# A change to a kernel

A Trainium2 kernel in raw Bass. Each change is traced through the code before it is run; then its result is given, and at the end why.

## The inputs

From the reference program:

~~~python
kernel_name = 'mk_prb_d2_jaxref_r8_49e8df'
~~~

The reference program's inputs, by name, type and shape:

~~~text
L0_attn_x: float32 [16, 256, 128]
L0_attn_Wqkv: float32 [384, 128]
L0_attn_Wout: float32 [128, 128]
L0_ffn_wg: float32 [128, 8]
L0_ffn_W: float32 [8, 128, 128]
L0_ffn_b: float32 [8, 128]
L1_attn_Wqkv: float32 [384, 128]
L1_attn_bqkv: float32 [384]
L1_attn_Wout: float32 [128, 128]
L1_attn_bout: float32 [128]
L1_attn_Wgate: float32 [128, 128]
L1_attn_bgate: float32 [128]
L1_attn_pos_bias: float32 [38, 16]
L1_ffn_gate_w: float32 [128, 8]
L1_ffn_gate_b: float32 [8]
L1_ffn_w1: float32 [8, 128, 512]
L1_ffn_b1: float32 [8, 512]
L1_ffn_w2: float32 [8, 512, 128]
L1_ffn_b2: float32 [8, 128]
L1_ffn_ws1: float32 [128, 512]
L1_ffn_bs1: float32 [512]
L1_ffn_ws2: float32 [512, 128]
L1_ffn_bs2: float32 [128]
~~~

## The kernel

This version passes the check below. Parts that the changes do not touch are left out, as marked.

~~~python
from contextlib import ExitStack
import concourse.bass as bass
from concourse import mybir
F32 = mybir.dt.float32
BF16 = mybir.dt.bfloat16
I32 = mybir.dt.int32
ALU = mybir.AluOpType
ACT = mybir.ActivationFunctionType
AX = mybir.AxisListType
P = 128
B, T, D = 16, 256, 128
H, DK = 16, 8
# ... lines 13 to 15 left out
SC = ST * P
# ... lines 17 to 20 left out
HROWS = 48
# ... lines 22 to 25 left out
BLK = 64
NB = T // BLK
PAIRS = H // 2
# ... lines 29 to 32 left out
PAIR_BLOCKS = ((0, 0), (1, T), (3, 2 * T - BLK))
RANK_BLOCKS = ((3, 0), (2, T), (0, 2 * T - BLK))
# ... lines 35 to 37 left out
LINE = T + BLK
HID = 512
HC = HID // P
SLOTS = 2 * P
BLOCKS = 2 * B * T // SLOTS + E
# ... lines 43 to 47 left out
def build(nc, x, wqkv0, wout0, wg0, w_exp0, b_exp0, wqkv1, bqkv1, wout1, bout1, wgate1, bgate1, pos_bias,
          gate_w, gate_b, w1, b1, w2, b2, ws1, bs1, ws2, bs2, out):
    scr_q = nc.dram_tensor("scr_q", (2, P, PAIRS * SC), BF16, kind="Internal").ap()
    scr_k = nc.dram_tensor("scr_k", (2, P, PAIRS * SC), BF16, kind="Internal").ap()
# ... lines 52 to 56 left out
    with ctx:
        def sb(name, shape, dt=F32):
            return ctx.enter_context(nc.sbuf_tensor(name, shape, dt))
        def sem(name):
            return ctx.enter_context(nc.semaphore(name))
# ... lines 62 to 66 left out
        two_ident = sb("two_ident", [P, BLK], BF16)
# ... lines 68 to 78 left out
        TW = PAIRS * T
        tables = sb("tables", [P, 4 * TW])
        key_table = tables[:, 0:TW].rearrange("p (a c) -> p a c", a=PAIRS)
        query_parts = tables[:, TW:2 * TW].bitcast(BF16).rearrange("p (h a c) -> p h a c", h=2, a=PAIRS)
        turned_key = tables[:, TW:2 * TW].rearrange("p (a c) -> p a c", a=PAIRS)
        turned_query = tables[:, 2 * TW:3 * TW].rearrange("p (a c) -> p a c", a=PAIRS)
# ... lines 85 to 89 left out
                block_bufs[name, u] = tables[:, at:at + width]
                at += width
        picked = tables[:, 0:2 * NT * D].rearrange("p (t k d) -> p t k d", k=2, d=D)
        ws1_sb = sb("ws1_sb", [P, HID])
        ws2_sb = sb("ws2_sb", [P, HC, D])
        pbT = sb("pbT", [H, len(OFFSETS)])
        lines = tables[0:H, 0:2 * LINE].rearrange("h (a c) -> h a c", a=2)
        slot0 = sb("slot0", [P, E])
        steps16 = sb("steps16", [P, B * T // SLOTS])
        numbers = sb("numbers", [P, BLOCKS])
        filled = sb("filled", [P, E])
        totals_last = sb("totals_last", [P, E])
        n_blocks = sb("n_blocks", [P, E])
        ends = [sb(f"ends{i}", [P, E]) for i in range(2)]
        block_e = sb("block_e", [P, BLOCKS])
        block_at = sb("block_at", [P, BLOCKS], I32)
        slots_at = sb("slots_at", [P, 2, NT], I32)
        slot0_of = sb("slot0_of", [P, E])
        token = sb("token", [P, NT])
        kept = sb("kept", [P, NT])
        gate0 = sb("gate0", [P, NT])
        slots0_at = sb("slots0_at", [P, NT], I32)
        slots0_from = sb("slots0_from", [P, NT], I32)
        xstat = sb("xstat", [P, SC])
        wraw = xstat[:].rearrange("p (c n) -> p c n", c=4)
        comb = sb("comb", [P, NT + ST, E])
        comb_s = sb("comb_s", [P, ST, E])
        combT = sb("combT", [4 * E + 2, P])
        acc = [sb(f"acc{i}", [P, ST, D]) for i in range(2)]
        spare = acc[0][:].rearrange("p t d -> p (t d)")
        passed = spare[:, 0:BLOCKS * E].rearrange("p (b e) -> p b e", e=E)
        many = spare[:, BLOCKS * E:BLOCKS * E + E * (B * T // SLOTS)].rearrange("p (e n) -> p e n", e=E)
        routes = sb("routes", [P, 3 * NT * E])
        rt = [routes[:, i * NT * E:(i + 1) * NT * E].rearrange("p (t e) -> p t e", e=E) for i in range(3)]
        rt += [xstat[:, i * NT * E:(i + 1) * NT * E].rearrange("p (t e) -> p t e", e=E) for i in range(2)]
        wraw1 = routes[:, 0:5 * P].rearrange("p (c n) -> p c n", c=5)
        rs = [sb(f"rs{i}", [P, NT]) for i in range(4)]
        eg = [sb(f"eg{u}", [P, SC]) for u in range(3)]
        brow = eg[0][0:E * HC + HC + 4, 0:P]
        unused = sb("unused", [P, 9])
        granules = sb("granules", [P, UNITS * 16])
        smax = sb("smax", [P, NB, PAIRS])
        mrest = sb("mrest", [P, NB, PAIRS])
        mparts = sb("mparts", [P, NB, 3, PAIRS], BF16)
        mT = sb("mT", [3 * PAIRS, 2, T], BF16)
        wT0 = sb("wT0", [P, 4, P])
        wv0 = sb("wv0", [P, P + E])
        stats = sb("stats", [P, NT, 6])
        moments = sb("moments", [P, NT, 2])
        var_eps = sb("var_eps", [P, NT])
        minus_half = sb("minus_half", [P, NT])
        rstd0 = sb("rstd0", [P, NT])
        newton = sb("newton", [P, NT])
        rstd = sb("rstd", [P, NT])
        shift = sb("shift", [P, NT])
        XNT = sb("XNT", [P, NS * SC])
        parts = {}
        for w in "qk":
            parts[w] = sb(f"{w}_parts", [P, 3, SC], BF16)
        rest = {w: sb(f"{w}_rest", [P, SC]) for w in "qk"}
        qs = [sb(f"qs{u}", [P, PAIRS, SC], BF16) for u in range(2)]
        ks = [sb(f"ks{u}", [P, PAIRS, SC], BF16) for u in range(2)]
        vals = [sb(f"vals{u}", [P, NB, PAIRS, VW]) for u in range(VB)]
        wide_all = sb("wide_all", [P, UNITS * 1024])
        wide = [wide_all[:, a:b] for a, b in ((0, HC * SLOTS), (HC * SLOTS, 2 * HC * SLOTS), (2 * HC * SLOTS, 2 * HC * SLOTS + HC * SC))]
        probs = [wide_all[:, i * 1024:(i + 1) * 1024] for i in range(UNITS)]
        heads_T = sb("heads_T", [P, 2, T // 32, 32])
        rden = sb("rden", [P, T // 32, 2, 2])
        divided = sb("divided", [P, T // 32, 2, 2, DK])
        ungated = heads_T[:, 0].rearrange("p q r -> p (q r)")
        heads = sb("heads", [P, T])
        psS = [ctx.enter_context(nc.psum_tensor(f"psS{i}", [P, 2, 512], F32)) for i in range(2)]
        psN = [ctx.enter_context(nc.psum_tensor(f"psN{i}", [P, 512], F32)) for i in range(2)]
        psA = ctx.enter_context(nc.psum_tensor("psA", [P, 512], F32))
        psB = ctx.enter_context(nc.psum_tensor("psB", [P, 512], F32))
        x_first, x_second, x_rest, x_last = sem("x_first"), sem("x_second"), sem("x_rest"), sem("x_last")
        w_in, wt_ps, wt_done, consts = sem("w_in"), sem("wt_ps"), sem("wt_done"), sem("consts")
        stat_done, mom_done, var_done, pow_done = sem("stat_done"), sem("mom_done"), sem("var_done"), sem("pow_done")
        newt, xn_done, xn_turned, xnT_done = sem("newt"), sem("xn_done"), sem("xn_turned"), sem("xnT_done")
# ... lines 169 to 175 stand in the diff
        rden_done, heads_done, out_ps, x_done = sem("rden_done"), sem("heads_done"), sem("out_ps"), sem("x_done")
        stored = [sem("stored0"), sem("stored1")]
        masks_done, ones_done = sem("masks_done"), sem("ones_done")
        late_in, later_in, wt1_ps, wt1_done = sem("late_in"), sem("later_in"), sem("wt1_ps"), sem("wt1_done")
        lines_done, lines_in = sem("lines_done"), sem("lines_in")
        key_table_in, query_table_in, pos_in = sem("key_table_in"), sem("query_table_in"), sem("pos_in")
        key_done, query_high, query_low = sem("key_done"), sem("query_high"), sem("query_low")
        cap_done, m_in = sem("cap_done"), sem("m_in")
        routing, loc_ps, route_exp, comb_done = sem("routing"), sem("loc_ps"), sem("route_exp"), sem("comb_done")
        counts_out = sem("counts_out")
        comb_s_done, combT_ps, combT_done = sem("comb_s_done"), sem("combT_ps"), sem("combT_done")
        bias_ps = sem("bias_ps")
        gate_ps, gate_read, eg_out = sem("gate_ps"), sem("gate_read"), sem("eg_out")
        ranked, maxed, neg_done, negT_ps, negT_done = sem("ranked"), sem("maxed"), sem("neg_done"), sem("negT_ps"), sem("negT_done")
        neg_step, lined, bias_added = sem("neg_step"), sem("lined"), sem("bias_added")
        combined, bias_step = sem("combined"), sem("bias_step")
        ONEHOT_AT, SHIFTED_AT, PLACED_AT, BOTH_AT, SECOND_AT, PLACED1_AT = 6, 7, 16, 38, 39, 46
        WT1 = 5
        LATE, LATER = 11, 16
        biased = sem("biased")
        slots_done, table_done = sem("slots_done"), sem("table_done")
        spare_in, slots_in = sem("spare_in"), sem("slots_in")
        x_in, w2_in, y_stored, picked_in = ([sem(f"{n}{u}") for u in range(2)] for n in ("x_in", "w2_in", "y_stored", "picked_in"))
        xb_turned, xb_done, b1_done, hidb_ps = sem("xb_turned"), sem("xb_done"), sem("b1_done"), sem("hidb_ps")
        gelub_done, yb_ps, yb_done, summed = sem("gelub_done"), sem("yb_ps"), sem("yb_done"), sem("summed")
        first_added = sem("first_added")
        slots0_done, slots0_in, b0_in = sem("slots0_done"), sem("slots0_in"), sem("b0_in")
        x0_in = [sem(f"x0_in{u}") for u in range(2)]
        y0_stored = [sem(f"y0_stored{u}") for u in range(2)]
        x0_turned, x0_done, y0_ps, y0_done = sem("x0_turned"), sem("x0_done"), sem("y0_ps"), sem("y0_done")
        logits_ps, normal_at = sem("logits_ps"), sem("normal_at")
        streamed = sem("streamed")
        yg_in = [sem(f"yg_in{u}") for u in range(2)]
        hid_ps, gelu_done, y_ps, y_used = sem("hid_ps"), sem("gelu_done"), sem("y_ps"), sem("y_used")
        block = ctx.enter_context(nc.Block())
        def steps(body, base=0):
            for s in range(base, base + NS):
                body(s, s == base, s == base + NS - 1)
        def weighed_by(n, i):
            return 3 * n + (1, 1, 2, 2, 3)[i]
        def rank_bank(unit):
            return psN[1] if unit % 3 == 2 else psS[0][:, unit % 3]
        def pair_of(i, w):
            return i // 2 + 4 * (i % 2) + 2 * w
        def normal_T(step, start=0, width=SC):
            return XNT[:, step % NS * SC + start:step % NS * SC + start + width]
        def backward(t):
            return bass.AP(tensor=t.tensor, offset=t.offset + T - 1, ap=[t.ap[0], [T, PAIRS], [-1, T]])
        def group_of(step):
            if step >= NS:
                return len(GROUPS) + step - NS
            return [step in group for group in GROUPS].index(True)
        def group_tiles(step):
            steps_of = range(step - NS, step - NS + 1) if step >= NS else GROUPS[group_of(step)]
            return slice(steps_of[0] * ST, (steps_of[-1] + 1) * ST)
        def normal_tile(step, t):
            return XN[:, step % NS * ST + t, :]
        def spread_over(t, pattern):
            return bass.AP(tensor=t[:].tensor, offset=t[:].offset, ap=pattern)
        x0 = [acc[u][:].rearrange("p t d -> p (t d)") for u in range(2)]
        x0T = [eg[1 + u][:] for u in range(2)]
        y0 = [tables[:, 3 * TW + u * CAP:3 * TW + (u + 1) * CAP] for u in range(2)]
        x_tiles = x.rearrange("b (t p) d -> p (b t) d", p=P)
        @block.sync
        def _(sp):
            sp.dma_start(X[:, 0:ST, :], x_tiles[:, 0:ST, :]).then_inc(x_first, 16)
            sp.dma_start(pbT[:], pos_bias.rearrange("o h -> h o"), allow_slow_non_contiguous=True).then_inc(pos_in, 16)
            sp.dma_start(wraw[:, 0:3, :], wqkv0.rearrange("(c p) d -> p c d", p=P)).then_inc(w_in, 16)
            sp.dma_start(wraw[:, 3, :], wout0).then_inc(w_in, 16)
            sp.dma_start(wv0[:, P:P + E], wg0).then_inc(w_in, 16)
            sp.dma_start(X[:, ST:2 * ST, :], x_tiles[:, ST:2 * ST, :]).then_inc(x_second, 16)
            sp.dma_start(X[:, 2 * ST:4 * ST, :], x_tiles[:, 2 * ST:4 * ST, :]).then_inc(x_rest, 16)
            layer = [0]
            def late(dst, src):
                sp.dma_start(dst, src).then_inc(late_in, 16)
            def later(dst, src):
                sp.dma_start(dst, src).then_inc(later_in, 16)
            late(wraw1[:, 0:3, :], wqkv1.rearrange("(c p) d -> p c d", p=P))
            late(wraw1[:, 3, :], wout1)
            late(wraw1[:, 4, :], wgate1)
            for i in range(2):
                late(acc[i][:], w_exp0[4 * i:4 * i + 4].rearrange("e f h -> f e h"))
            late(brow[0:E * HC, :], b1.rearrange("e (c p) -> (e c) p", p=P))
            late(brow[E * HC:E * HC + HC, :], bs1.rearrange("(c p) -> c p", p=P))
            for c in range(2):
                sp.dma_start(brow[E * HC + HC + c:E * HC + HC + c + 1, :].rearrange("c (a d n) -> c a d n", a=2, d=DK),
                             bqkv1[c * P:(c + 1) * P].rearrange("(c n a d) -> c a d n", c=1, n=PAIRS, a=2),
                             allow_slow_non_contiguous=True).then_inc(late_in, 16)
            late(brow[E * HC + HC + 2:E * HC + HC + 3, :], bgate1.rearrange("(c p) -> c p", p=P))
            late(brow[E * HC + HC + 3:E * HC + HC + 4, :], bqkv1[2 * P:3 * P].rearrange("(c p) -> c p", p=P))
            x_rows = x.rearrange("b t d -> (b t) d")
            def fill_slots(first, rows):
                sp.dma_start(x_slots[first:first + rows, :].rearrange("(p a) d -> p (a d)", p=P),
                             x_rows[0:rows, :].rearrange("(p a) d -> p (a d)", p=P)).then_inc(spare_in, 16)
            fill_slots(0, B * T // 2)
            def spread(step):
                for n, i in ((0, 0), (1, 0), (0, 1), (0, 2), (1, 1), (1, 2)):
                    w, scr, done = "qk"[n], (scr_q, scr_k)[n], (hi_done, mid_done, lo_done)[i]
                    sp.wait_ge(done, 2 * step + n + 1)
                    first, copies, stride = PLACES[w][i]
                    for h2 in range(2):
                        sp.dma_start(bass.AP(tensor=scr.tensor,
                                             offset=scr.offset + (P * (step % 2) + BLK * h2 + DK * first) * PAIRS * SC,
                                             ap=[[SC, BLK], [DK * stride * PAIRS * SC, copies], [1, SC]]),
                                     bass.AP(tensor=parts[w][:].tensor,
                                             offset=parts[w][BLK * h2:BLK * (h2 + 1), i, :].offset,
                                             ap=[[3 * SC, BLK], [0, copies], [1, SC]])).then_inc(scratch_in, 16)
                sp.wait_ge(scratch_in, 192 * (step + 1))
            def load(step):
                if step >= 2:
# ... lines 286 to 291 stand in the diff
                        sp.dma_start(to[step % 2][rows].rearrange("r a t -> r (a t)"), scr[step % 2, rows, :]).then_inc(qk_in[step % 2], 16)
            def load_maxima(m):
                sp.wait_ge(negT_done, m + 1)
                n = m + B
                for h2 in range(2):
                    at = BLK * h2 + HROWS
                    sp.dma_start(qs[n // 2 % 2][at:at + 3, :, n % 2 * T:(n % 2 + 1) * T], mT[:, h2, :]).then_inc(m_in, 16)
            def load_table(to, a, heads_at, done):
                for u, h2 in enumerate(heads_at):
                    sp.dma_start(to[BLK * u:BLK * (u + 1)],
                                 bass.AP(tensor=scr_line.tensor, offset=scr_line.offset + (a * H + h2) * LINE,
                                         ap=[[1, BLK], [2 * LINE, PAIRS], [1, T]])).then_inc(done, 16)
            spread(0)
            load(0)
            sp.dma_start(X[:, 4 * ST:NT, :], x_tiles[:, 4 * ST:NT, :]).then_inc(x_last, 16)
            spread(1)
            load(1)
            sp.wait_ge(lines_done, 1)
            sp.dma_start(scr_line.rearrange("a h c -> h a c"), lines).then_inc(lines_in, 16)
            sp.dma_start(b0_all, b_exp0.rearrange("(a e) d -> a (e d)", a=1).to_broadcast([P, E * D])).then_inc(b0_in, 16)
            later(bias_g[:], gate_b.rearrange("(a n) -> a n", a=1).to_broadcast([P, E]))
            later(wv1[:, P:P + E], gate_w)
            later(ws1_sb[:], ws1)
            later(ws2_sb[:], ws2.rearrange("(c p) n -> p c n", p=P))
            for t in range(ST):
                later(bdiag1[E * t:E * (t + 1), t, :], b2)
                later(bdiag1[4 * E:4 * E + 1, t, :], bs2.rearrange("(a n) -> a n", a=1))
                later(bdiag1[4 * E + 1:4 * E + 2, t, :], bout1.rearrange("(a n) -> a n", a=1))
            def body(s, first, last):
                if s + 2 < NS:
                    spread(s + 2)
                if s + 2 < NS:
                    load(s + 2)
                if s == 0:
                    sp.wait_ge(lines_in, 16)
                    load_table(turned_key, 0, (0, 1), key_table_in)
                    load_table(turned_query, 1, (0, 0), query_table_in)
                    fill_slots(B * T // 2, B * T // 2)
                if s == 1:
                    sp.wait_ge(query_low, 1)
                    load_table(turned_query, 1, (1, 1), query_table_in)
            steps(body)
            layer[0] = 1
            spread(NS)
            load(NS)
            spread(NS + 1)
            load(NS + 1)
            load_maxima(0)
            def body1(s, first, last):
                n = 2 * s
                if s + 2 < 2 * NS:
                    spread(s + 2)
                load_maxima(n + 1 - B)
                if not last:
                    load_maxima(n + 2 - B)
                if s + 2 < 2 * NS:
                    load(s + 2)
                rows = (BLOCKS * SLOTS - B * T) // 2
                if s - NS < 2:
                    fill_slots(B * T + (s - NS) * rows, rows)
            steps(body1, NS)
            def load_block(j, u):
                e = sp.value_load(block_at[0:1, bass.ds(j, 1)], min_val=0, max_val=E - 1)
                if not (isinstance(j, int) and j < 2):
                    sp.wait_ge(hidb_ps, HC * (j - 1))
                sp.dma_start(block_bufs["x", u].rearrange("p (a d) -> p a d", a=2),
                             x_slots[bass.ds(j * SLOTS, SLOTS), :].rearrange("(a p) d -> p a d", p=P)).then_inc(x_in[u], 16)
                sp.dma_start(block_bufs["w1", u], w1[bass.ds(e, 1)].rearrange("a p n -> (a p) n")).then_inc(x_in[u], 16)
            def load_second(j, u):
                e = sp.value_load(block_at[0:1, bass.ds(j, 1)], min_val=0, max_val=E - 1)
                if not (isinstance(j, int) and j < 2):
                    sp.wait_ge(yb_ps, j - 1)
                sp.dma_start(block_bufs["w2", u].rearrange("p (c n) -> p c n", c=HC),
                             w2[bass.ds(e, 1)].rearrange("a (c p) n -> p (a c) n", p=P)).then_inc(w2_in[u], 16)
            def store_block(j, u):
                sp.wait_ge(yb_done, j + 1)
                sp.dma_start(y_slots[bass.ds(j * SLOTS, SLOTS), :].rearrange("(a p) d -> p a d", p=P),
                             block_bufs["y", u].rearrange("p (a d) -> p a d", a=2)).then_inc(y_stored[u], 16)
            sp.wait_ge(table_done, 1)
# ... lines 371 to 396 left out
        def _(pool):
# ... lines 398 to 426 left out
            def constant_rows(u):
                return pool.memset(ks[u][:].rearrange("p a t -> p (a t)").bitcast(F32), TWO_ONES)
# ... lines 429 to 444 left out
            def lower_query_table(h2):
                pool.wait_ge(query_high, h2 + 1)
                pool.wait_ge(lo_done, (8, 2 * NS)[h2])
                low_half = query_parts[BLK:P, h2]
                pool.tensor_tensor(low_half, backward(turned_query[BLK:P]), low_half, ALU.subtract).then_inc(query_low, 1)
# ... lines 450 to 479 left out
            def body(s, first, last):
# ... lines 481 to 483 left out
                elif s + 2 < NS and s not in (2, 3, 4):
# ... lines 485 to 549 left out
        def _(dve):
# ... lines 551 to 588 left out
            def clip(n, i):
                dve.wait_ge(exp_done, UNITS * n + i + 1)
                if i == 4:
                    to = probs[i].rearrange("p (a c) -> p a c", a=8)
                    top = bass.AP(tensor=cap[:].tensor, offset=cap[:].offset, ap=[[2 * T, P], [0, 8], [1, P]])
                else:
                    to = probs[i].rearrange("p (a c) -> p a c", a=2)
                    top = bass.AP(tensor=cap[:].tensor, offset=cap[:].offset, ap=[[2 * T, P], [0, 2], [1, 2 * T]])
                dve.scalar_tensor_tensor(out=to, in0=to, scalar=CLIP_LO, in1=top, op0=ALU.max, op1=ALU.min).then_inc(clipped, 1)
# ... lines 598 to 635 left out
            for u in range(VB):
                for h2 in range(2):
                    rows = slice(BLK * h2, BLK * (h2 + 1))
                    for h in range(2):
                        dve.memset(vals[u][rows, :, :, 2 * DK + h:2 * DK + h + 1], float(h == h2))
            dve.wait_ge(masks_done, 1)
            for h2 in range(2):
                rows = slice(BLK * h2, BLK * (h2 + 1))
                last = dve.tensor_copy(two_ident[rows, :], ident[rows, rows])
# ... lines 645 to 653 left out
            here, back = BLK - 1, T - 1
# ... lines 655 to 662 left out
            for h2 in range(2):
                rows = slice(BLK * h2, BLK * (h2 + 1))
                for _, at in PAIR_BLOCKS:
                    last = dve.tensor_copy(cap[rows, at:at + BLK], triangle[rows, rows])
# ... lines 667 to 811 left out
            def add_bias(n, i):
                dve.wait_ge(scored, UNITS * n + i + 1)
                dve.wait_ge(weighed, weighed_by(n - 1, i))
                if i == 4:
                    to = probs[i].rearrange("p (h g c) -> p h g c", h=2, g=4)
                    ps = psS[1][:].rearrange("p h (g c) -> p h g c", g=4)
                    table = key_table[:, :, 0:P].rearrange("p (g h) c -> p h g c", h=2)
                    last = [dve.tensor_tensor(to[:, h], ps[:, h], table[:, h], ALU.add) for h in range(2)][-1]
                else:
                    to = probs[i].rearrange("p (w c) -> p w c", w=2)
                    for b, at in PAIR_BLOCKS:
                        width = T - BLK * b
                        p0 = pair_of(i, 0)
                        last = dve.tensor_tensor(to[:, :, at:at + width], psS[1][:, :, at:at + width],
                                                 key_table[:, p0:p0 + 3:2, 0:width], ALU.add)
                last.then_inc(biased, 1)
            def maxima(m, i):
                for w in range(2):
                    unit = 2 * (UNITS * m + i) + w
                    dve.wait_ge(ranked, unit + 1)
                    dve.tensor_reduce(out=granules[:, 16 * i + 8 * w:16 * i + 8 * (w + 1)],
                                      in_=rank_bank(unit).rearrange("p (g c) -> p g c", c=BLK), axis=AX.X, op=ALU.max).then_inc(maxed, 1)
# ... lines 834 to 1022 left out
            def combine(s, pair, u):
# ... lines 1024 to 1026 left out
                for k in range(2):
                    for t in range(ST):
# ... lines 1029 to 1032 left out
                        done = dve.scalar_tensor_tensor(out=acc[u][:, t, :],
# ... lines 1034 to 1052 left out
        def _(act):
            act.wait_ge(wt_ps, 1)
            for c in range(2):
                act.activation(wT0[:, c, :].rearrange("p (a d n) -> p n a d", a=2, d=DK),
                               psA[:, c * P:(c + 1) * P].rearrange("p (n a d) -> p n a d", n=PAIRS, a=2), ACT.Copy)
# ... lines 1058 to 1060 left out
            act.activation(wv0[:, 0:P].rearrange("p (a n d) -> p a n d", a=2, n=PAIRS),
                           wT0[:, 2, :].rearrange("p (n a d) -> p a n d", a=2, n=PAIRS), ACT.Copy).then_inc(wt_done, 1)
# ... lines 1063 to 1072 left out
            def project(step, first):
                if not first:
                    act.wait_ge(scratch_in, 192 * step)
# ... lines 1076 to 1085 left out
            def values_out(step):
                for u, ps in enumerate((psB, psA) if layer[0] else (psA, psB)):
# ... lines 1088 to 1093 left out
                    for h2 in range(2):
                        rows = slice(BLK * h2, BLK * (h2 + 1))
                        at = vals[n % VB][rows, :, :, DK * h2:DK * (h2 + 1)]
                        last = act.activation(at, ps[rows, 0:T].rearrange("p (b a d) -> p b a d", b=NB, d=DK), ACT.Copy)
# ... lines 1098 to 1122 left out
            for c in range(2):
                act.activation(wT1[:, c, :].rearrange("p (a d n) -> p n a d", a=2, d=DK),
                               psA[:, c * P:(c + 1) * P].rearrange("p (n a d) -> p n a d", n=PAIRS, a=2), ACT.Copy,
# ... lines 1126 to 1128 left out
            act.activation(wv1[:, 0:P].rearrange("p (a n d) -> p a n d", a=2, n=PAIRS),
                           psA[:, 2 * P:3 * P].rearrange("p (n a d) -> p a n d", a=2, n=PAIRS), ACT.Copy).then_inc(wt1_done, 1)
# ... lines 1131 to 1215 left out
            def maxima_out(m):
# ... lines 1217 to 1220 left out
                act.activation(mT[:].rearrange("r h (b i) -> r h b i", b=NB),
                               ps[0:3 * PAIRS, :].rearrange("r (b h i) -> r h b i", b=NB, h=2), ACT.Copy).then_inc(negT_done, 1)
# ... lines 1223 to 1270 left out
                for c in range(HC):
                    act.wait_ge(hid_ps, HC * s + c + 1)
                    act.activation(wide[2][:, c * SC:(c + 1) * SC], psS[c // 2][:, c % 2, :], ACT.Gelu,
                                   bias=bcol[:, E * HC + c:E * HC + c + 1]).then_inc(gelu_done, 1)
                    if c == 1:
                        combT_out(s)
            def blocks(j, u):
                act.wait_ge(b1_done, j + 1)
                if not (isinstance(j, int) and j < 2):
                    act.wait_ge(yb_ps, j - 1)
                for c in range(HC):
                    act.wait_ge(hidb_ps, HC * j + 2 * (c // 2) + 2)
                    act.activation(wide[u][:, c * SLOTS:(c + 1) * SLOTS], psS[u][:, c // 2, c % 2 * SLOTS:(c % 2 + 1) * SLOTS],
                                   ACT.Gelu, bias=block_bufs["b1", u][:, c:c + 1]).then_inc(gelub_done, 1)
            shared(0)
            for j in range(2):
                blocks(j, j)
            with act.Fori(1, BLOCKS // 2) as i:
                for u in range(2):
                    blocks(2 * i + u, u)
            with act.Fori(FRONT, NS) as s:
                shared(s)
        @block.tensor
        def _(pe):
            pe.wait_ge(masks_done, 1)
            pe.wait_ge(w_in, 48)
            for c in range(4):
                last = pe.transpose(psA[:, c * P:(c + 1) * P], wraw[:, c, :], ident[:])
            last.then_inc(wt_ps, 1)
            def turn(step):
                pe.wait_ge(xn_done, step + 1)
                for t in range(ST):
                    last = pe.transpose(psA[:, t * P:(t + 1) * P], normal_tile(step, t), ident[:])
                last.then_inc(xn_turned, 1)
            def project(step):
                pe.wait_ge(xnT_done, step + 1)
                w = wT1 if layer[0] else wT0
                pe.matmul(psA[:], w[:, 0, :], normal_T(step), start=True, stop=True).then_inc(q_ps, 1)
                pe.matmul(psB[:], w[:, 1, :], normal_T(step), start=True, stop=True).then_inc(k_ps, 1)
            def value_product(step, u, ps, wv):
                for b in range(NB):
                    for h2 in range(2):
                        at = u * T + b * BLK
                        last = pe.matmul(ps[BLK * h2:BLK * (h2 + 1), b * BLK:(b + 1) * BLK], normal_T(step, at, BLK),
                                         wv[:, h2 * BLK:(h2 + 1) * BLK], start=(b == 0), stop=True, skip_group_check=True)
                last.then_inc(v_ps, 1)
            def logits(wv):
                for r, ps in enumerate((psA, psB)):
                    for g in range(4):
                        at = r * NT // 2 * P + 32 * g
                        last = pe.matmul(ps[32 * g:32 * g + E, :], wv[:, P:P + E],
                                         bass.AP(tensor=XNT[:].tensor, offset=XNT[:, at:at + 1].offset,
                                                 ap=[[NS * SC, P], [P, NT // 2], [1, 32]]), start=True, stop=True, skip_group_check=True)
                last.then_inc(logits_ps, 1)
            def values(step):
                for u, ps in ((0, psA), (1, psB)):
                    pe.wait_ge(rest_done, 2 * min(step + (step > 0), NS - 1) + u + 1)
                    if u and step > 1:
                        pe.wait_ge(x_done, 2 * step - 2)
                    value_product(step, u, ps, wv0)
            def values_read(n):
                pe.wait_ge(v_out, n)
            def score_unit(n, i, ps, rows, done):
                qb, kb, t0 = qs[n // 2 % 2], ks[n // 2 % 2], n % 2 * T
                cells = []
                if i < 4:
                    for b, at in PAIR_BLOCKS:
                        cells += [(w, pair_of(i, w), b, at) for w in range(2)]
                else:
                    cells += [(p % 2, p, 2, p // 2 * P) for p in range(PAIRS)]
                begun = set()
                for w, p, b, at in cells:
                    width = T - BLK * b
                    for h2 in range(2):
                        r = BLK * h2
                        last = pe.matmul(ps[r:r + BLK, w, at:at + width], kb[r:r + rows, p, t0 + BLK * b:t0 + BLK * (b + 1)],
                                         qb[r:r + rows, p, t0 + BLK * b:t0 + T], start=(w not in begun), stop=True, skip_group_check=True)
                    begun.add(w)
                if done is not None:
# ... lines 1350 to 1356 stand in the diff
                score_unit(n, i, psS[c % 2], HROWS, scored)
            def weigh(n, k):
                u = 0 if layer[0] else n % 2
                if layer[0]:
                    pe.wait_ge(exp_done, UNITS * n + (2, 4, 5)[k])
                else:
                    pe.wait_ge(clipped, UNITS * n + (2, 4, 5)[k])
                if k == 0:
                    pe.wait_ge(v_out, n + 1)
                    if layer[0]:
                        pe.wait_ge(heads_turned, n)
                    elif n >= 2:
                        pe.wait_ge(heads_turned, n - 1)
                if k < 2:
                    cells = [(b, at, k, [(k + 2 * g, 2 * k + g // 2, g % 2) for g in range(4)]) for b, at in PAIR_BLOCKS]
                else:
                    cells = [(2, None, j, [(2 * g + j, 4, j) for g in range(4)]) for j in range(2)]
                for b, at, a, group in cells:
                    width = T - BLK * b
                    to = a * T + BLK * b
                    for g, (p, i, w) in enumerate(group):
                        from_ = w * 2 * T + (p // 2 * P if at is None else at)
                        last = pe.matmul(psN[u][VW * g:VW * (g + 1), to:to + width], vals[n % VB][:, b, p, :],
                                         probs[i][:, from_:from_ + width], start=(k == 0 and b == 0), stop=(k == 2),
                                         skip_group_check=True)
                last.then_inc(weighed, 1)
            def out_project(u, n):
                pe.wait_ge(heads_done, n + 1)
                ps = psB if u else psA
                for t in range(2):
                    last = pe.matmul(ps[:, t * D:(t + 1) * D], heads[:, t * P:(t + 1) * P], (wT1 if layer[0] else wT0)[:, 3, :],
                                     start=True, stop=True)
                last.then_inc(out_ps, 1)
            layer = [0]
            pe.wait_ge(wt_done, 2)
            turn(0)
            project(0)
            values(0)
            values_read(1)
            turn(1)
            values_read(2)
            pe.wait_ge(late_in, 16 * LATE)
            pe.wait_ge(xnT_done, 2)
            for e in range(4):
                last = pe.transpose(psA[:, e * P:(e + 1) * P], acc[0][:, e, :], ident[:])
            last.then_inc(wt1_ps, 1)
            for e in range(4):
                last = pe.transpose(psB[:, e * P:(e + 1) * P], acc[1][:, e, :], ident[:])
            last.then_inc(wt1_ps, 1)
            pe.wait_ge(wt1_done, 1)
            for c in range(4):
                last = pe.transpose(psA[:, c * P:(c + 1) * P], wraw1[:, c, :], ident[:])
            last.then_inc(wt1_ps, 1)
            pe.wait_ge(wt1_done, 2)
            pe.transpose(psB[:, 0:P], wraw1[:, 4, :], ident[:])
            nb = E * HC + HC + 4
            pe.transpose(psB[:, P:P + nb], brow, ident[0:nb, 0:nb]).then_inc(wt1_ps, 1)
            pe.wait_ge(wt1_done, WT1)
            project(1)
            pe.wait_ge(rest_done, 3)
            turn(2)
            pe.wait_ge(ones_done, 1)
            pe.wait_ge(masks_done, 3)
            def count_tokens(chosen):
                flat = chosen.rearrange("p t e -> p (t e)")
                pe.matmul(psB[:, 0:NT * E], upper[:], flat, start=True, stop=True)
                pe.matmul(psB[:, NT * E:2 * NT * E], ones_sq[:], flat, start=True, stop=True).then_inc(loc_ps, 1)
            def turn_expert(e):
                ps = psA if e % 4 < 2 else psB
                pe.wait_ge(x0_in[e % 2], 16 * (e // 2 + 1))
                for t in range(ST):
                    last = pe.transpose(ps[:, t * P:(t + 1) * P], x0[e % 2][:, t * D:(t + 1) * D], ident[:])
                last.then_inc(x0_turned, 1)
            def expert(e):
                ps = psN[e % 4 < 2]
                pe.wait_ge(x0_done, e + 1)
                for t in range(ST):
                    last = pe.matmul(ps[:, t * D:(t + 1) * D], x0T[e % 2][:, t * P:(t + 1) * P], w0T[:, e, :],
                                     start=True, stop=True)
# ... lines 1436 to 1462 left out
                if s == 1:
                    pe.wait_ge(xnT_done, 6)
                    turn(6)
                if experts:
                    turn_expert(e)
                score(n, 3)
                if s == 1:
                    pe.wait_ge(xnT_done, 7)
                    turn(7)
                if e > 0:
                    pe.wait_ge(y0_done, e)
                weigh(n, 0)
                if s + 2 < NS:
                    if s == 0:
                        pe.wait_ge(xnT_done, 4)
                    if s == 1:
                        pe.wait_ge(xnT_done, 8)
                    if s == 2:
                        pe.wait_ge(counts_out, 1)
                    if experts:
                        pe.wait_ge(x0_done, e + 1)
                    project(s + 2)
                score(n, 4)
                if n:
                    pe.wait_ge(rest_done, 2 * min(s + 2, NS - 1) + 2)
                    out_project(1, n - 1)
                if experts:
                    pe.wait_ge(heads_done, n)
                    expert(e)
                    pe.wait_ge(rest_done, 2 * min(s + 2, NS - 1) + 1)
                    turn_expert(e + 1)
                score(n + 1, 0)
                weigh(n, 1)
                score(n + 1, 1)
                if experts:
                    pe.wait_ge(y0_done, e + 1)
                    expert(e + 1)
                weigh(n, 2)
                score(n + 1, 2)
                if not last:
                    if experts:
                        pe.wait_ge(x0_done, e + 2)
                    values(s + 1)
                score(n + 1, 3)
                if experts:
                    pe.wait_ge(y0_done, e + 2)
                weigh(n + 1, 0)
                if not last:
                    values_read(n + 4)
                if s == 0:
                    turn(4)
                if s == 1:
                    logits(wv0)
                if experts:
                    pe.wait_ge(x_done, n)
                    turn_expert(e + 2)
                score(n + 1, 4)
                if s == 0:
                    pe.wait_ge(xnT_done, 5)
                if s == 1:
                    pe.wait_ge(logits_out, 1)
                out_project(0, n)
                if experts:
                    pe.wait_ge(heads_done, n + 1)
                    expert(e + 2)
                    turn_expert(e + 3)
            steps(body)
            weigh(B - 1, 1)
            weigh(B - 1, 2)
            layer[0] = 1
            def score1(n, i):
                c = UNITS * n + i
                if i == 0:
                    pe.wait_ge(m_in, 32 * (n - B + 1))
                if c == UNITS * B:
                    pe.wait_ge(exp_done, c)
                else:
                    pe.wait_ge(biased, c - UNITS * B)
                score_unit(n, i, psS[1], HROWS + 3, scored)
            def rank(m, i):
                n = m + B
                if i == 0:
                    pe.wait_ge(qk_in[n // 2 % 2], 64 * (n // 4 + 1))
                if m == 0 and i == 0:
                    pe.wait_ge(exp_done, UNITS * B)
                    pe.wait_ge(query_low, 2)
                qb, kb, t0 = qs[n // 2 % 2], ks[n // 2 % 2], n % 2 * T
                for w in range(2):
                    unit = 2 * (UNITS * m + i) + w
                    bank = rank_bank(unit)
                    if unit >= 3:
                        pe.wait_ge(maxed, unit - 2)
                    if unit == 2:
                        pe.wait_ge(heads_turned, B)
                    if i < 4:
                        cells = [(pair_of(i, w), b, at) for b, at in RANK_BLOCKS]
                    else:
                        cells = [(p, 1, p // 2 * P) for p in range(w, PAIRS, 2)]
                    for c, (p, b, at) in enumerate(cells):
                        width = BLK * (b + 1)
                        for h2 in range(2):
                            r = BLK * h2
                            pe.matmul(bank[r:r + BLK, at:at + width], qb[r:r + HROWS, p, t0 + BLK * b:t0 + BLK * (b + 1)],
                                      kb[r:r + HROWS, p, t0:t0 + width], start=(c == 0), stop=True, skip_group_check=True)
                    if i < 4:
                        for p, b, at in cells:
                            width = BLK * (b + 1)
                            for h2 in range(2):
                                last = pe.matmul(bank[BLK * h2:BLK * (h2 + 1), at:at + width], two_ident[:],
                                                 query_parts[:, h2, p, T - width:T], start=False, stop=True, skip_group_check=True)
                    else:
                        for h2 in range(2):
                            last = pe.matmul(bank[BLK * h2:BLK * (h2 + 1), :], two_ident[:],
                                             query_parts[:, h2, w:PAIRS:2, P:T], start=False, stop=True, skip_group_check=True)
                    last.then_inc(ranked, 1)
            def turn_maxima(m):
                pe.wait_ge(neg_done, m + 1)
                n = m + B
                if m:
                    pe.wait_ge(negT_done, m)
                ps = psB if m % 2 == 0 else psA
                values_read(min(n + 2 + n % 2, TOTAL))
                pe.wait_ge(x_done, n - 2)
                for b in range(NB):
                    last = pe.matmul(ps[0:3 * PAIRS, b * P:(b + 1) * P], mparts[:, b].rearrange("p k a -> p (k a)"), ident16[:],
                                     start=True, stop=True)
                last.then_inc(negT_ps, 1)
            def turn_weights(n):
                pe.wait_ge(comb_s_done, n + 1)
                pe.transpose(psA[0:4 * E, 0:P], comb_s[:].rearrange("p t e -> p (t e)"), ident[:]).then_inc(combT_ps, 1)
            def bias_product(n):
                pe.wait_ge(combT_done, n + 1)
                pe.matmul(psA[:], combT[:], bdiag1[:].rearrange("k t d -> k (t d)"), start=True, stop=True).then_inc(bias_ps, 1)
            def gate(step):
                pe.matmul(psA[:], wT1[:, 4, :], normal_T(step), start=True, stop=True).then_inc(gate_ps, 1)
            def values1(step):
                for u, ps in ((0, psB), (1, psA)):
                    if u == 0:
                        pe.wait_ge(rest_done, 2 * min(step + (step > NS), 2 * NS - 1) + 2)
                    else:
                        pe.wait_ge(rest_done, 2 * min(step + (step > NS), 2 * NS - 1) + 1)
                    value_product(step, u, ps, wv1)
            pe.wait_ge(wt1_done, WT1)
            pe.wait_ge(later_in, 16 * LATER)
            pe.wait_ge(x_done, B - 1)
            turn(NS)
            pe.wait_ge(xnT_done, NS + 1)
            gate(NS)
            pe.wait_ge(gate_read, 1)
            project(NS)
            layer[0] = 0
            pe.wait_ge(rest_done, 2 * NS + 2)
            out_project(1, B - 1)
            layer[0] = 1
            pe.wait_ge(x_done, B)
            values1(NS)
            values_read(B + 2)
            turn(NS + 1)
            project(NS + 1)
            pe.wait_ge(rest_done, 2 * NS + 4)
            for i in range(UNITS):
                rank(0, i)
            turn_maxima(0)
            def body1(s, first, last):
                n = 2 * s
# ... lines 1628 to 1788 left out
~~~

## The check

Each version is built for the chip and then run in the instruction-level simulator with its race detector on. The run must end, and the outputs must be finite and agree with the reference within bounds. A version can fail by a data race, a semaphore race, a deadlock, NaN or inf, wrong values, a read of memory that it has not written, or a refusal by the build. The simulator fills memory that was never written with NaN and refuses most reads of bytes that still belong to an earlier tile. The race detector takes semaphore waits and drains, with what follows from them, as order. Queue order serves between TensorE's matmuls and transposes, except in the row-tile case below; on another engine it does not order a compute instruction's write after an earlier compute instruction's read, whatever the distance. It also counts as data races, when nothing orders them, two engines on one PSUM bank and 32-partition quadrant, reads included; two matmuls from different row tiles of one tiling mode into one bank and quadrant; and two Pool instructions in which different Q7 cores both read or both write the same 16 partitions, the cores being counted from each operand's start partition. A wait on an engine's compute instruction covers its earlier compute instructions. Most reads of SBUF or PSUM bytes last written under another tensor's name are refused, padding included.

## Change 1, to the kernel above

~~~diff
--- before.py
+++ after.py
@@ -169,7 +169,7 @@
         q_ps, k_ps, v_ps = sem("q_ps"), sem("k_ps"), sem("v_ps")
         hi_done, rest_done, mid_done, lo_done = sem("hi_done"), sem("rest_done"), sem("mid_done"), sem("lo_done")
         v_out, logits_out = sem("v_out"), sem("logits_out")
-        scratch_in = sem("scratch_in")
+        scratch_in, first_in = sem("scratch_in"), sem("first_in")
         qk_in = [sem(f"qk_in{u}") for u in range(2)]
         scored, exp_done, clipped, weighed = sem("scored"), sem("exp_done"), sem("clipped"), sem("weighed")
         heads_turned, divided_done, ungated_done = sem("heads_turned"), sem("divided_done"), sem("ungated_done")
@@ -286,6 +286,15 @@
                     sp.wait_ge(scored, 2 * UNITS * (step - 1))
                 else:
                     sp.wait_ge(consts, 5)
+                if step == 0:
+                    for u in range(2):
+                        cols = slice(u * T, (u + 1) * T)
+                        for scr, to in ((scr_q, qs), (scr_k, ks)):
+                            for h2 in range(2):
+                                rows = slice(BLK * h2, BLK * h2 + HROWS)
+                                sp.dma_start(to[0][rows, :, cols], scr[0, rows, :].rearrange("r (a t) -> r a t", a=PAIRS)[:, :, cols])\
+                                    .then_inc(qk_in[0] if u else first_in, 16)
+                    return
                 for scr, to in ((scr_q, qs), (scr_k, ks)):
                     for h2 in range(2):
                         rows = slice(BLK * h2, BLK * h2 + HROWS)
@@ -1350,7 +1359,9 @@
                     last.then_inc(done, 1)
             def score(n, i):
                 c = UNITS * n + i
-                if i == 0:
+                if i == 0 and n == 0:
+                    pe.wait_ge(first_in, 64)
+                elif i == 0:
                     pe.wait_ge(qk_in[n // 2 % 2], 64 * (n // 4 + 1))
                 if c >= 2:
                     pe.wait_ge(exp_done, c - 1)
~~~

### Trace

1. The hunks in order.
 - Hunk 1 adds one semaphore, `first_in`.
 - Hunk 2 gives `load(0)` its own body. It issues eight DMAs instead of four, split by token columns `cols` (0:256, then 256:512). Sources are `scr_q[0]` and `scr_k[0]`; destinations are `qs[0]` and `ks[0]`, rows 0:48 and 64:112. The u=0 four increment `first_in`, the u=1 four increment `qk_in[0]`, then it returns.
 - Hunk 3 makes `score(0, 0)` wait for `first_in` at 64 instead of `qk_in[0]` at 64.

2. Shapes. A step holds two batches, since `t0 = n % 2 * T` is 0 or 256 and `values` uses `u * T`. So SC is 512 and ST is 4. The source row has PAIRS*SC = 8*512 elements. It is viewed as `r (a t)` with a=8, so t=512, and `[:, :, cols]` is 48 x 8 x 256. The destination `to[0][rows, :, cols]` is also 48 x 8 x 256. The last dim is contiguous with 512-byte runs, both sides are bf16, and the SBUF partition is dim 0 only. These operands are legal for a DMA on the sync queue. Two `cols` values and both row ranges together cover what the old four DMAs covered.

3. Counts on the new semaphore. There are four u=0 DMAs (two tensors times two h2), each adding 16, so `first_in` ends at 64. `pe.wait_ge(first_in, 64)` needs all of them. No other printed line increments it. It can be neither passed early nor starved.

4. Counts on `qk_in[0]`. Step 0 adds 4*16 = 64 from u=1. `load(2)` adds 64 for 128, `load(4)` gives 192. At n=1, i=0, the `elif` waits for 64*(1//4+1) = 64 on `qk_in[0]`. At n=4 it is 128. In the second layer, n=16 gives 64*5 = 320, the fifth load on that parity (steps 0, 2, 4, 6, 8). The totals are unchanged.
 Can `load(2)` feed the wait for 64 at n=1? `load(2)` is behind `sp.wait_ge(scored, 2 * UNITS * (step - 1))`, which is 10 with five units per batch. That needs batch 1's units scored, all after that PE wait. There is no semaphore race here.

5. Does `score(0, i)` read only u=0 columns? `score_unit` has t0 = 0 for n=0 and reads `kb[..., t0 + BLK*b : ...]` and `qb[..., t0 + BLK*b : t0 + T]`, that is columns 0 to 255. Those are the u=0 DMAs' bytes. Batch 1 reads 256:512 after its own wait. RAW on `qs[0]` and `ks[0]` is ordered for both halves.

6. WAR on `qs[0]` and `ks[0]`: `load(2)` overwrites them after scored 10. Every unit of n=0 and n=1 is complete, and PE passed both waits. The u=1 writes of `load(0)` are also ordered before it. This closes at `scored`.

7. RAW on scratch. `spread(0)` ends with `sp.wait_ge(scratch_in, 192 * (step + 1))`, which is 192 for twelve DMAs, before `load(0)` is issued. All eight reads see landed data.

8. The remaining side is who keeps `scr_q[0]` and `scr_k[0]` until the eight reads are done. The next writer of that half is `spread(2)`, called in `body(0)` on SP. Its destination offset is `P * (step % 2)` = 0 rows, and rows cover `[1, SC]`, all 512 columns, over `BLK` (channel, pair) rows per copy. This overlaps the source rows of the u=1 reads, columns 256:512.
 Its first DMA is gated by `sp.wait_ge(hi_done, 2 * step + n + 1)` = 5. The question is whether `hi_done` 5 follows the completion of the u=1 DMAs.

9. SP's waits between `load(0)` and `spread(2)`: `spread(1)` waits `hi_done`, `mid_done`, `lo_done` for step 1 and `scratch_in` 384. `load(1)` waits `consts` 5. Then comes `lines_done` 1. None is `qk_in[0]` or `first_in`. Being on one queue does not help: the Trainium skill's DMA page states that two DMAs through the same engine are not ordered, and that completion semaphores are the ordering an author has.

10. The path through PE before the change: high parts for step 2 come from `q_ps` of `project(2)`. In PE's `body` with s=0 the order is `score(n, 3)`, `weigh(n, 0)`, `project(s + 2)`, `score(n, 4)`, and only then `score(n + 1, 0)`. Formerly `score(0, 0)` waited `qk_in[0]` 64, which covered every read of `scr[0]`, so `project(2)`, `hi_done` 5 and `spread(2)` all followed it.
 Now `score(0, 0)` waits `first_in` 64, covering only u=0. The first PE wait covering u=1 is at `score(1, 0)`, behind `project(2)` in program order. So `project(2)` no longer carries it.

11. Could `hi_done` 5 still follow `score(1, 0)` by another engine's order? The producer's place in its loop is left out. The printed PE waits bear on it: for n > 0, `pe.wait_ge(rest_done, 2 * min(s + 2, NS - 1) + 2)` stands before `out_project(1, n - 1)` and therefore before `score(n + 1, 0)`. The rests of step s+2, for q and k, must be finished before `score(n + 1, 0)` is issued, or the loop would lock. So the split of step s+2 does not wait for batch n+1's scores. At s=0 that wait is skipped by `if n`, so a different placement for s=0 alone cannot be excluded from the printed lines. The printed ACT `project` waits only `scratch_in` at 192*step = 384, satisfied by spread(1). Nothing there touches `qk_in[0]`.

12. A second look at `first_in`: does its completion imply the u=1 DMAs? They are issued after the u=0 ones, so no. The scratch reads of u=1 and the writes of `spread(2)` are unordered. In time the u=1 loads probably finish long before, so values would likely be right, but the detector takes waits and drains, with what follows from them, as order, and not time.

13. Later steps: `load(1)` is unchanged, and `score(2, 0)` waits all of `qk_in[1]` 64 before `project(3)`, which releases `spread(3)`. `load(2)` is covered at `score(4, 0)` before `project(4)`. Only step 0 lost its cover.

14. Weighing. Counts, shapes and SBUF ordering close, and no cycle appears, since `first_in` needs only DMAs already issued. The open fault is the DRAM write-after-read: `spread(2)` into `scr_q[0]`/`scr_k[0]` against the u=1 reads of `load(0)`, whose completion is first waited for at `score(1, 0)`, after `project(2)`. The forecast is a data race. The residual doubt is the unseen placement of step 2's split at s=0.

Verdict before the run: it fails with a data race (chance of passing: 13 in 100).

### Result

The version passed the check.

## Why change 1 passed

A near version failed with a semaphore race:

~~~text
SemaphoreRace: PE (I-5404) waits for semaphore $126 qk_in0 >= 64, which can be met by SP (I-91) (incremented it to 16), SP (I-92) (incremented it to 32), SP (I-93) (incremented it to 48), SP (I-94) (incremented it to 64) and also by SP (I-95) (incremented it to 80), SP (I-96) (incremented it to 96), SP (I-97) (incremented it to 112), SP (I-98) (incremented it to 128): on hardware the wait may pass after either.
~~~

From that version to this one:

~~~diff
--- before.py
+++ after.py
@@ -170,5 +170,5 @@
         hi_done, rest_done, mid_done, lo_done = sem("hi_done"), sem("rest_done"), sem("mid_done"), sem("lo_done")
         v_out, logits_out = sem("v_out"), sem("logits_out")
-        scratch_in = sem("scratch_in")
+        scratch_in, first_in = sem("scratch_in"), sem("first_in")
         qk_in = [sem(f"qk_in{u}") for u in range(2)]
         scored, exp_done, clipped, weighed = sem("scored"), sem("exp_done"), sem("clipped"), sem("weighed")
@@ -216,7 +216,4 @@
         def rank_bank(unit):
             return psN[1] if unit % 3 == 2 else psS[0][:, unit % 3]
-        def loaded_by(n):
-            halves = 1 if n // 2 % 2 == 0 and n else 0
-            return 64 * (n // 4 + 1 + halves)
         def pair_of(i, w):
             return i // 2 + 4 * (i % 2) + 2 * w
@@ -297,5 +294,5 @@
                                 rows = slice(BLK * h2, BLK * h2 + HROWS)
                                 sp.dma_start(to[0][rows, :, cols], scr[0, rows, :].rearrange("r (a t) -> r a t", a=PAIRS)[:, :, cols])\
-                                    .then_inc(qk_in[0], 16)
+                                    .then_inc(qk_in[0] if u else first_in, 16)
                     return
                 for scr, to in ((scr_q, qs), (scr_k, ks)):
@@ -1363,6 +1360,8 @@
             def score(n, i):
                 c = UNITS * n + i
-                if i == 0:
-                    pe.wait_ge(qk_in[n // 2 % 2], loaded_by(n))
+                if i == 0 and n == 0:
+                    pe.wait_ge(first_in, 64)
+                elif i == 0:
+                    pe.wait_ge(qk_in[n // 2 % 2], 64 * (n // 4 + 1))
                 if c >= 2:
                     pe.wait_ge(exp_done, c - 1)
@@ -1555,5 +1554,5 @@
                 n = m + B
                 if i == 0:
-                    pe.wait_ge(qk_in[n // 2 % 2], loaded_by(n))
+                    pe.wait_ge(qk_in[n // 2 % 2], 64 * (n // 4 + 1))
                 if m == 0 and i == 0:
                     pe.wait_ge(exp_done, UNITS * B)
~~~

The deciding rule is a skill-page rule, and the message applies it: DMAs in flight that share a semaphore can fill each other's count. In the near version all eight DMAs of `load(0)` incremented `qk_in[0]`, and `loaded_by(0)` gives 64. The message lists I-91 to I-94 and also I-95 to I-98 as able to meet that wait. Here `.then_inc(qk_in[0] if u else first_in, 16)` gives each group of four its own total of 64. `score(0, 0)` waits for the first group and `score(1, 0)` for the second. `load(2)` cannot supply the second, because it follows `scored` at 10.

The other risk is `spread(2)` overwriting `scr_q[0]` and `scr_k[0]` while the second group reads them. `spread(1)` is issued after those reads and ends at `scratch_in` 384. The skill's DMA page says that on one queue of one SDMA engine a later completion implies earlier reads have finished. The outer dims of 48 and 64 both give 16 engines, so the full count covers every engine used. That closes the hazard on the chip by the page. That the checker credits this same path is likely, since the pass names no path.

The trace in hindsight. Step 9 went wrong. It listed `scratch_in` 384 among SP's waits and dismissed it because two DMAs on one engine are not ordered. That rule concerns reading what an earlier DMA writes. The same page guarantees earlier reads once a later descriptor on that queue and engine completes, and this hazard is a write after such reads. The printed order `load(0)`, `spread(1)`, `sp.wait_ge(scratch_in, 192 * (step + 1))` and the row counts 48 and 64 would have shown it.

Steps 10 and 12 then took the first PE wait as the only cover. Step 11 looked for one under `if n` and missed that at s=0 `values(1)` waits for `rest_done` 5 only after `score(1, 2)`, so the split of step 2 could fall later than assumed. Step 13's "Only step 0 lost its cover" falls too. Steps 2 to 7 hold, and steps 3 and 4 close the semaphore risk that the near version met. The fault named in step 14 is not in the passing version.

To carry over. When a load is split so that its last part loses its consumer's wait, look for a later DMA on the same queue whose full count is waited for. For a write after that load's reads, check that both DMAs use the same SDMA engines before calling it unordered.
